# A change to a kernel

A Trainium2 kernel in raw Bass. Each change is traced through the code before it is run; then its result is given, and at the end why.

## The inputs

The reference program's inputs, by name, type and shape:

~~~text
x: float32 [10000, 512]
src: int32 [2500]
dst: int32 [2500]
edge_attr_8: float32 [2500, 8]
edge_weight: float32 [2500]
node_vec: float32 [10000]
L0_gnn_ln_g: float32 [512]
L0_gnn_ln_b: float32 [512]
L0_gnn_Wq: float32 [512, 512]
L0_gnn_bq: float32 [512]
L0_gnn_Wk: float32 [512, 512]
L0_gnn_bk: float32 [512]
L0_gnn_Wv: float32 [512, 512]
L0_gnn_bv: float32 [512]
L0_gnn_W1: float32 [512, 512]
L0_gnn_b1: float32 [512]
L0_gnn_W2: float32 [512, 512]
L0_gnn_b2: float32 [512]
L0_ffn_Wr: float32 [512, 4]
L0_ffn_br: float32 [4]
L0_ffn_Wgate: float32 [4, 512, 4]
L0_ffn_bgate: float32 [4, 4]
L0_ffn_W1: float32 [16, 512, 32]
L0_ffn_W3: float32 [16, 512, 32]
L0_ffn_W2: float32 [16, 32, 512]
L1_gnn_W0_1: float32 [512, 512]
L1_gnn_W1_1: float32 [512, 512]
L1_gnn_b1: float32 [512]
L1_gnn_W0_2: float32 [512, 512]
L1_gnn_W1_2: float32 [512, 512]
L1_gnn_b2: float32 [512]
L1_ffn_router_w: float32 [512, 8]
L1_ffn_w1: float32 [8, 512, 32]
L1_ffn_b1: float32 [8, 32]
L1_ffn_w2: float32 [8, 32, 512]
L1_ffn_b2: float32 [8, 512]
L1_ffn_gamma: float32 [8, 512]
L1_ffn_beta: float32 [8, 512]
~~~

## The kernel

This version passes the check below. Parts that the changes do not touch are left out, as marked.

~~~python
from contextlib import ExitStack
import concourse.bass as bass
from concourse import mybir
F32 = mybir.dt.float32
F32R = mybir.dt.float32r
BF16 = mybir.dt.bfloat16
I32 = mybir.dt.int32
ALU = mybir.AluOpType
ACT = mybir.ActivationFunctionType
X_AXIS = mybir.AxisListType.X
P = 128
D = 512
KC = D // P
N = 10000
NG = 20
T = 4
GR = T * P
NT = NG * T
NPAD = NG * GR
E = 2500
ET = 20
EG = ET // T
EP = ET * P
# ... lines 24 to 29 left out
XS = 4
# ... lines 31 to 36 left out
def ds(a, n):
    return bass.ds(a, n)
# ... lines 39 to 42 left out
def hold(eng):
    eng.nop(nofuse=True)
class Steps:
    def __init__(self, eng, sem, base=0):
        self.eng, self.sem, self.base, self.n = eng, sem, base, 0
    def __call__(self, ins):
        ins.then_inc(self.sem, 1)
        self.n += 1
        return ins
    def settle(self):
        self.eng.wait_ge(self.sem, self.base + self.n)
    def link(self, ins):
        self(ins)
        self.settle()
# ... lines 57 to 61 left out
    def sb(self, name, shape, dt=F32):
        return self.stack.enter_context(self.nc.sbuf_tensor(f"{self.tag}_{name}", shape, dt, side=self.side))
    def ps(self, name):
        return self.stack.enter_context(self.nc.psum_tensor(f"{self.tag}_{name}", [P, D], F32))
    def sem(self, name):
        self.sems.append(self.nc.alloc_semaphore(name=f"{self.tag}_{name}"))
        return self.sems[-1]
# ... lines 69 to 257 left out
def attention_phase(nc, a, k):
    with ExitStack() as stack:
# ... lines 260 to 265 left out
        bias = c.sb("bias", [P, 3, KC])
# ... lines 267 to 278 left out
        with ExitStack() as inner:
# ... lines 280 to 282 left out
            places = ci.sb("places", [P, 3 * ET], I32)
# ... lines 284 to 325 left out
            def _(pool):
# ... lines 327 to 344 left out
                for n, x in enumerate("sd"):
                    pool.wait_ge(chain, 8 * (n + 1))
                    for t in range(ET):
                        pool.indirect_dma_start(k.slots[x][:, :],
                                                bass.IndirectOffsetOnAxis(ap=slot_at[x][:, t:t + 1], axis=0),
                                                own_place[:, t:t + 1], None, bounds_check=NPAD - 1,
                                                oob_is_err=False).then_inc(slots_out, 16)
# ... lines 352 to 441 left out
def project_edges(nc, a, k, stack, hi, lo, bias, headsel, scores, value):
    c = Core(nc, stack, "qkv")
    rows = {x: c.sb(f"rows_{x}", [P, T, D]) for x in "sd"}
    at = {x: c.sb(f"at_{x}", [P, T], I32) for x in "sd"}
    st = {x: c.sb(f"st_{x}", [P, T, 6]) for x in "sd"}
    mv = {x: c.sb(f"mv_{x}", [P, T, 2]) for x in "sd"}
    ve = {x: c.sb(f"ve_{x}", [P, T]) for x in "sd"}
    r1 = {x: c.sb(f"r1_{x}", [P, T]) for x in "sd"}
    r2 = {x: c.sb(f"r2_{x}", [P, T]) for x in "sd"}
    shift = {x: c.sb(f"shift_{x}", [P, T]) for x in "sd"}
# ... lines 452 to 460 left out
    at_made = c.sem("at_made")
    rows_in = {x: [c.sem(f"rows_in_{x}{t}") for t in range(T)] for x in "sd"}
    stats = {x: c.sem(f"stats_{x}") for x in "sd"}
# ... lines 464 to 473 left out
    def gather(pool, g, x):
        n = "sd".index(x)
        pool.wait_ge(turned[x], 4 * g + 4)
        hold(pool)
        pool.tensor_copy(at[x][:], k.rec["s"][:, ds(4 * g, T), n]).then_inc(at_made, 1)
        pool.wait_ge(at_made, 3 * g + n + 1)
        hold(pool)
        for t in range(T):
            pool.indirect_dma_start(rows[x][:, t, :], None, a["x"][:, :],
                                    bass.IndirectOffsetOnAxis(ap=at[x][:, t:t + 1], axis=0),
                                    bounds_check=NPAD - 1, oob_is_err=False).then_inc(rows_in[x][t], 16)
# ... lines 485 to 501 left out
    def statistics(v, g, x):
        s = Steps(v, stats[x], NST * g)
        for t in range(T):
            v.wait_ge(rows_in[x][t], 16 * g + 16)
            hold(v)
            ins = v.bn_stats(st[x][:, t, :], rows[x][:, t, :])
            if t == T - 1:
                s.link(ins)
        for t in range(T):
            if t == 0:
                hold(v)
            ins = v.bn_aggr(mv[x][:, t, :], st[x][:, t, :])
            if t == T - 1:
                s.link(ins)
        var, mean = mv[x][:, :, 1], mv[x][:, :, 0]
        s(v.tensor_scalar(shift[x][:], mean, -1.0, None, ALU.mult))
        s(v.tensor_scalar(ve[x][:], var, 1e-5, None, ALU.add))
        return s
# ... lines 520 to 530 left out
    def split_lo(v, g, x, t, turn):
        v.wait_ge(hi_made[x], 4 * g + t + 1)
        v.tensor_tensor(xl[x][:, :, t * P:t * P + P], tr[turn][:].rearrange("p (c n) -> p c n", n=P),
                        xh[x][:, :, t * P:t * P + P].bitcast(F32), ALU.subtract).then_inc(lo_made[x], 1)
    @block.vector
    def _(v):
        v.sem_inc(k_out, 1)
        v.sem_inc(score_out, 1)
# ... lines 539 to 576 left out
    def norm(act_, g, x, t):
        if t == 0:
            act_.wait_ge(stats[x], NST * g + NST)
# ... lines 580 to 586 left out
    def _(act_):
        act_.sem_inc(v_out, 4)
# ... lines 589 to 593 left out
        def body(g, last):
# ... lines 595 to 607 left out
            for cc in range(KC):
# ... lines 609 to 611 left out
                act_.activation(value[:, cc, ds(g * GR + 1, GR)], pp[cc % 2][:], ACT.Identity,
                                bias=bias[:, 2, cc:cc + 1]).then_inc(v_out, 1)
# ... lines 614 to 630 left out
    def _(pe):
        pe.sem_inc(attr_turned, 1)
        pe.sem_inc(score_done, 2)
        pe.sem_inc(turned["s"], 4)
        pe.sem_inc(turned["d"], 4)
# ... lines 636 to 639 left out
        def body(g, last_group):
# ... lines 641 to 650 left out
            pe.wait_ge(at_made, 3 * g + 3)
# ... lines 652 to 683 left out
def aggregate_values(nc, a, k, stack, hi, lo, headsel2, scores, value):
    c = Core(nc, stack, "agg")
    pen = c.sb("pen", [HEADS, EP + 1])
    best = c.sb("best", [HEADS, EP])
    expo = c.sb("expo", [HEADS, EP])
    ah, al = c.sb("ah", [P, KC, GR], F32R), c.sb("al", [P, KC, GR], F32R)
    out = c.sb("out", [P, 2, D])
    pa = [c.ps(f"pa{n}") for n in range(KC)]
# ... lines 692 to 698 stand in the diff
    @block.vector
    def _(v):
        v.sem_inc(weighted, KC)
        s = Steps(v, chain)
        s.link(v.tensor_scalar(pen[:], same[0:HEADS, :], -1.0, 1e30, ALU.add, ALU.mult))
        s.link(v.tensor_tensor_scan(best[:], pen[:, 0:EP], scores[:], 0.0, ALU.add, ALU.max))
        s.link(v.tensor_tensor_scan(best[:, ::-1], pen[:, EP:0:-1], best[:, ::-1], -1e30, ALU.add, ALU.max))
        s(v.tensor_tensor(scores[:], scores[:], best[:], ALU.subtract))
        v.wait_ge(exp_done, 1)
        s.link(v.tensor_tensor_scan(best[:], same[0:HEADS, 0:EP], expo[:], 0.0, ALU.mult, ALU.add))
        s.link(v.tensor_tensor_scan(best[:, ::-1], same[0:HEADS, EP:0:-1], best[:, ::-1], 0.0, ALU.mult, ALU.max))
# ... lines 710 to 712 left out
        def scan(g, cc):
            v.wait_ge(spread, 4 * g + cc + 1)
            cols = value[:, cc, ds(g * GR + 1, GR)]
# ... lines 716 to 719 left out
        def low(g, cc):
            v.wait_ge(hi_made, 4 * g + cc + 1)
            v.tensor_tensor(al[:, cc, :], value[:, cc, ds(g * GR + 1, GR)], ah[:, cc, :].bitcast(F32),
                            ALU.subtract).then_inc(lo_made, 1)
        def body(g, last):
            for t in range(T):
                if not last:
                    scan(g + 1, t)
                v.wait_ge(row_done, 4 * g + t + 1)
                v.wait_ge(stored[t % 2], 32 * g + 16 * (t // 2) + 16)
                v.tensor_tensor(out[:, t % 2, :], po[t % 2][:], k.b12[:], ALU.add).then_inc(row_out, 1)
# ... lines 731 to 733 left out
        for cc in range(KC):
            scan(0, cc)
        for cc in range(KC):
# ... lines 737 to 741 left out
    def _(act_):
        act_.wait_ge(chain, 4)
        act_.activation(expo[:], scores[:], ACT.Exp).then_inc(exp_done, 1)
        with act_.Fori(0, EG) as g:
            for cc in range(KC):
                act_.wait_ge(summed, 4 * g + cc + 1)
                if cc == 0:
                    act_.wait_ge(row_out, 4 * g + 2)
                act_.activation(ah[:, cc, :], value[:, cc, ds(g * GR + 1, GR)], ACT.Copy).then_inc(hi_made, 1)
    @block.tensor
    def _(pe):
# ... lines 753 to 759 left out
        def body(g, last):
            if not last:
                spread_weights(g + 1)
            for t in range(T):
                pe.wait_ge(row_out, 4 * g + t + 1)
                for cc in range(KC):
# ... lines 766 to 768 left out
                    last = split3(pe, po[t % 2][:], (ah[:, cc, sl], al[:, cc, sl]),
                                  (hi["w12"][:, cc, :], lo["w12"][:, cc, :]), cc == 0, cc == KC - 1)
                last.then_inc(row_done, 1)
# ... lines 772 to 775 left out
    @block.sync
    def _(sp):
# ... lines 778 to 789 stand in the diff
    with ExitStack() as stack:
        c = Core(nc, stack, "d0")
# ... lines 792 to 794 left out
        val = c.sb("val", [P, T, D])
        at = c.sb("at", [P, T], I32)
        xf = c.sb("xf", [P, T, D])
        xh, xl = ([c.sb(f"{n}{i}", [P, KC, GR], F32R) for i in range(2)] for n in ("xh", "xl"))
        logit_t = c.sb("logit_t", [SETS * 4, GR])
        act_out = c.sb("act_out", [P, 2, GR])
# ... lines 801 to 808 stand in the diff
        gain = c.sb("gain", [P, T])
        rbias = c.sb("rbias", [P, SETS * 4])
        before = c.sb("before", [P, 4, 4])
# ... lines 812 to 821 left out
        pa, pc, po = ([c.ps(f"{n}{i}") for i in range(2)] for n in ("pa", "pc", "po"))
# ... lines 823 to 829 left out
        weight_high = [c.sem(f"weight_high{n}") for n in range(4)]
        weight_low = [c.sem(f"weight_low{n}") for n in range(4)]
# ... lines 832 to 838 stand in the diff
        pow_done = [c.sem(f"pow_done{n}") for n in range(3)]
        x0_normed, x1_made, x1_normed, x2_made, y_made = (c.sem(n) for n in ("x0_normed", "x1_made", "x1_normed", "x2_made", "y_made"))
        turned, xh_made, xl_made = (c.sem(n) for n in ("turned", "xh_made", "xl_made"))
        up_done, gate_done, mixed, tanh_done = (c.sem(n) for n in ("up_done", "gate_done", "mixed", "tanh_done"))
        gated, hidden, hh_made, hl_made = (c.sem(n) for n in ("gated", "hidden", "hh_made", "hl_made"))
        down_done, logits_done, logits_out, logits_turned = (
            c.sem(n) for n in ("down_done", "logits_done", "logits_out", "logits_turned"))
        route, exp_done, mix_turned, mix_out = (c.sem(n) for n in ("route", "exp_done", "mix_turned", "mix_out"))
        block = stack.enter_context(nc.Block())
        NSTAT, NROUTE = 4, 25
        def bodies(eng, body):
            body(0, 0)
            with eng.Fori(0, (NG - XS) // XS) as i:
                for c_ in range(1, XS + 1):
                    body(i, c_)
            for c_ in range(NG - XS + 1, NG):
                body(0, c_)
        def in_range(i, c_, ahead):
            return not isinstance(i, int) or 0 <= c_ + ahead < NG
        @block.sync
        def _(sp):
            sp.sem_inc(y_out[0], 16)
            sp.sem_inc(y_out[1], 16)
# ... lines 862 to 865 left out
            def body(i, c_):
# ... lines 867 to 869 left out
                for t in range(T):
                    sp.wait_ge(y_made, 4 * g + t + 1)
                    sp.dma_start(k.y[ds(g * GR + t * P, P), :], y[:, t % 2, :]).then_inc(y_out[t % 2], 16)
# ... lines 873 to 887 left out
            body(0, NG)
# ... lines 889 to 891 left out
        def _(pool):
            s = Steps(pool, consts)
# ... lines 894 to 899 left out
            for m, off in ((expert, 0), (expert2, EXPERTS0 * HID1)):
                s.link(pool.affine_select(out=m[:], in_=m[:], compare_op=ALU.is_ge, fill=0.0, base=off,
                                          pattern=[[1, D]], channel_multiplier=-HID1))
# ... lines 903 to 979 stand in the diff
            hold(v)
            for t in range(T):
                ins = v.bn_aggr(mv[n][:, t, :], st[n][:, t, :])
            s.link(ins)
            s(v.tensor_scalar(shift[n][:], mv[n][:, :, 0], -1.0, None, ALU.mult))
            s(v.tensor_scalar(ve[n][:], mv[n][:, :, 1], 1e-5, None, ALU.add))
        @block.vector
# ... lines 987 to 992 stand in the diff
                v.memset(part[:, :, SETS * 4:P].bitcast(F32), 0.0).then_inc(consts, 1)
            v.memset(parts[:, :, 2 * EXPERTS0:P].bitcast(F32), 0.0).then_inc(consts, 1)
            v.wait_ge(routed_in, 16)
            def split_low(n):
                v.wait_ge(weight_high[n], 1)
                v.tensor_tensor(weights[n][3][:], weights[n][1], weights[n][2][:].bitcast(F32), ALU.subtract)\
                 .then_inc(weight_low[n], 1)
            def front0(i, c_):
                g = i * XS + c_
                v.wait_ge(x_in[c_ % XS], i * 16 + 16 * (c_ // XS + 1))
                if in_range(i, c_, -1):
                    v.wait_ge(x0_normed, 4 * g)
                hold(v)
                statistics(v, g, c_ % XS, 0)
            def front0_end(g):
                v.wait_ge(pow_done[0], g + 1)
                v.tensor_scalar(gain[:], rs[0][:], 1.0, None, ALU.add).then_inc(shift_made[0], 1)
                v.tensor_tensor(shift[0][:], shift[0][:], rs[0][:], ALU.mult).then_inc(shift_made[0], 1)
            def front1(i, c_):
                g = i * XS + c_
                v.wait_ge(x1_made, 4 * g + 4 + 4)
                if in_range(i, c_, -1):
                    v.wait_ge(x1_normed, 4 * g)
                hold(v)
                statistics(v, g, c_ % XS, 1)
            def front1_end(g):
                v.wait_ge(pow_done[1], g + 1)
                v.tensor_tensor(shift[1][:], shift[1][:], rs[1][:], ALU.mult).then_inc(shift_made[1], 1)
            def low(g, n, t):
                v.wait_ge(xh_made, 4 * g + t + 1)
                v.tensor_tensor(xl[n][:, :, t * P:t * P + P], ptr[:].rearrange("p (c n) -> p c n", n=P),
                                xh[n][:, :, t * P:t * P + P].bitcast(F32), ALU.subtract).then_inc(xl_made, 1)
            def chunk(g, cc):
                h = act_out[:, cc % 2, :]
                v.wait_ge(tanh_done, 4 * g + cc + 1)
                v.scalar_tensor_tensor(h, h, 1.0, pa[cc % 2][:], ALU.add, ALU.mult).then_inc(gated, 1)
                v.wait_ge(gated, 8 * g + 2 * cc + 1)
                v.wait_ge(gate_done, 4 * g + cc + 1)
                v.tensor_tensor(h, h, pc[cc % 2][:], ALU.mult).then_inc(gated, 1)
# ... lines 1032 to 1051 stand in the diff
                def link(ins):
                    s.link(ins)
                    if s.n in between:
# ... lines 1055 to 1061 left out
                s(v.tensor_tensor(prob[:], prob[:], total[:].unsqueeze(2).broadcast_to([P, NS, 4]), ALU.subtract))
# ... lines 1063 to 1089 left out
                v.wait_ge(mix_turned, g + 1)
                link(v.tensor_copy(parts[:, :, 0:EXPERTS0], mix[:]))
                s(v.tensor_tensor(parts[:, :, EXPERTS0:2 * EXPERTS0], mix[:], parts[:, :, 0:EXPERTS0].bitcast(F32),
# ... lines 1093 to 1123 stand in the diff
                    back(g, u, 0)
                    back(g, u, 1)
                back(g, u, 2)
                back(g, u, 3)
            front0(0, 0)
# ... lines 1129 to 1147 stand in the diff
        def _(act_):
            def split_high(n):
                act_.wait_ge(weight_in[n], 16)
                act_.activation(weights[n][2][:], weights[n][1], ACT.Copy).then_inc(weight_high[n], 1)
            def norm0(g, u, t):
                if t == 0:
                    act_.wait_ge(shift_made[0], 2 * g + 2)
                act_.activation(x[u][:, t, :], x[u][:, t, :], ACT.Identity, bias=shift[0][:, t:t + 1],
                                scale=gain[:, t:t + 1]).then_inc(x0_normed, 1)
            def norm1(g, u):
                act_.wait_ge(shift_made[1], g + 1)
                for t in range(T):
                    act_.wait_ge(turned, 4 * g + t + 1)
                    act_.activation(xf[:, t, :], x[u][:, t, :], ACT.Identity, bias=shift[1][:, t:t + 1],
                                    scale=rs[1][:, t:t + 1]).then_inc(x1_normed, 1)
# ... lines 1163 to 1166 left out
            def tanh(g, cc):
                act_.wait_ge(up_done, 4 * g + cc + 1)
                act_.wait_ge(hl_made, 4 * g + cc + 1)
                act_.activation(act_out[:, cc % 2, :], pa[cc % 2][:], ACT.Tanh, scale=0.5).then_inc(tanh_done, 1)
            def split(g, cc):
                act_.wait_ge(hidden, 4 * g + cc + 1 + 2)
                if cc == 0:
                    act_.wait_ge(down_done, 4 * g + 4)
                act_.activation(hh[:, cc, :], act_out[:, cc % 2, :], ACT.Copy).then_inc(hh_made, 1)
# ... lines 1176 to 1179 left out
                act_.wait_ge(route, NROUTE * g + 3)
                act_.activation(prob[:], prob[:], ACT.Exp).then_inc(exp_done, 1)
# ... lines 1182 to 1190 stand in the diff
            def body(i, c_):
# ... lines 1192 to 1201 stand in the diff
                if behind:
                    finish(g - 1, u, 0)
                if mid:
                    high(g + 1, n1, 1)
                tanh(g, 1)
                if behind:
                    finish(g - 1, u, 1)
                if front:
                    norm0(g + 2, u2, 0)
                if mid:
                    high(g + 1, n1, 2)
                split(g, 1)
                if front:
                    norm0(g + 2, u2, 1)
                    norm0(g + 2, u2, 2)
                tanh(g, 2)
                if mid:
                    high(g + 1, n1, 3)
                if front:
                    norm0(g + 2, u2, 3)
                if behind:
                    finish(g - 1, u, 2)
                    finish(g - 1, u, 3)
                split(g, 2)
                tanh(g, 3)
                if mid:
                    logits_copy(g + 1)
                split(g, 3)
                if mid:
# ... lines 1231 to 1236 left out
            norm1(0, 0)
            for t in range(T):
                high(0, 0, t)
            split_high(1)
            split_high(2)
# ... lines 1242 to 1247 stand in the diff
        def _(pe):
            pe.sem_inc(turned, 4)
            pe.sem_inc(down_done, 4)
            pe.sem_inc(mix_turned, 1)
# ... lines 1252 to 1289 left out
            def down(g, t, ccs):
                sl = slice(t * P, t * P + P)
                for cc in ccs:
                    if cc == 0:
                        pe.wait_ge(x2_made, 4 * g + t + 1)
                    pe.wait_ge(hl_made, 4 * g + cc + 1 + 2)
                    last = split3(pe, po[t % 2][:], (hh[:, cc, sl], hl[:, cc, sl]),
                                  (w["w2"][0][:, cc, :], w["w2"][1][:, cc, :]), cc == 0, cc == KC - 1)
                    if cc == KC - 1:
                        last.then_inc(down_done, 1)
            def body(i, c_):
                g, n, n1 = i * XS + c_, c_ % 2, (c_ + 1) % 2
                mid = in_range(i, c_, 1)
# ... lines 1303 to 1310 left out
                if mid:
# ... lines 1312 to 1314 left out
                if mid:
                    turn(g + 1, 2)
                up(g, n, 2, "w1", pa, up_done)
                if mid:
# ... lines 1319 to 1322 left out
                if mid:
                    logits(g + 1, n1)
                up(g, n, 3, "w3", pc, gate_done)
                spread(g, 3)
# ... lines 1327 to 1335 stand in the diff
                turn(0, t, True)
            pe.wait_ge(weight_low[3], 1)
# ... lines 1338 to 1342 left out
def messages(nc, k, tag, source, jobs, table, beside=None, empty_rows=False):
    with ExitStack() as stack:
# ... lines 1345 to 1349 left out
        at = c.sb("at", [P, T], I32)
# ... lines 1351 to 1356 left out
        po = [c.ps(f"po{n}") for n in range(2)]
        at_made = c.sem("at_made")
        rows_in = [c.sem(f"rows_in{t}") for t in range(T)]
        scaled, turned, summed, hi_made, lo_made, done, row_out = (
            c.sem(n) for n in ("scaled", "turned", "summed", "hi_made", "lo_made", "done", "row_out"))
# ... lines 1362 to 1366 left out
        def _(pool):
            with pool.Fori(0, EG) as g:
                pool.wait_ge(scaled, 4 * g + 4)
                hold(pool)
                pool.tensor_copy(at[:], k.rec["d"][:, ds(T * g, T), 0]).then_inc(at_made, 1)
                pool.tensor_copy(weights[:], k.rec["d"][:, ds(T * g, T), 2].bitcast(F32)).then_inc(at_made, 1)
                pool.wait_ge(at_made, 2 * g + 2)
                for t in range(T):
                    pool.wait_ge(turned, 4 * g + t + 1)
                    hold(pool)
                    pool.indirect_dma_start(rows[:, t, :], None, source[:, :],
                                            bass.IndirectOffsetOnAxis(ap=at[:, t:t + 1], axis=0),
                                            bounds_check=NPAD - 1, oob_is_err=False).then_inc(rows_in[t], 16)
            if beside:
                beside.constants(pool)
        def copy_row(act_, g, t):
            act_.wait_ge(done, 4 * g + t + 1 + 2)
            act_.wait_ge(stored[t % 2], 32 * g + 16 * (t // 2) + 16)
            act_.activation(out[:, t % 2, :], po[t % 2][:], ACT.Copy).then_inc(row_out, 1)
        @block.scalar
        def _(act_):
            act_.sem_inc(row_out, 2)
            act_.sem_inc(scaled, 4)
            def scale(g, t):
                act_.wait_ge(rows_in[t], 16 * g + 16)
                act_.wait_ge(at_made, 2 * g + 2)
# ... lines 1393 to 1424 left out
        def _(v):
            v.sem_inc(lo_made, 4)
# ... lines 1427 to 1454 left out
        def _(pe):
            pe.sem_inc(turned, 4)
            pe.sem_inc(done, 2)
# ... lines 1458 to 1464 left out
            def product(g, t):
                pe.wait_ge(lo_made, 4 * g + t + 1 + 4)
                pe.wait_ge(row_out, 4 * g + t + 1)
# ... lines 1468 to 1488 left out
        def _(sp):
            sp.sem_inc(stored[0], 16)
            sp.sem_inc(stored[1], 16)
            if empty_rows:
                sp.dma_start(table[EP:EP + P, :], k.zeros[:]).then_inc(zero_rows, 16)
# ... lines 1494 to 1497 left out
            with sp.Fori(0, EG) as g:
                for t in range(T):
                    sp.wait_ge(row_out, 4 * g + t + 3)
# ... lines 1501 to 1505 left out
def conv_phase(nc, a, k):
    with ExitStack() as stack:
# ... lines 1508 to 1512 left out
        at = c.sb("at", [P, T], I32)
        diag = c.sb("diag", [P, NT])
        dg, dg2 = c.sb("dg", [P, T]), c.sb("dg2", [P, T])
        bias = [c.sb(f"bias{n}", [P, D]) for n in range(2)]
        yh, yl, hh, hl = (c.sb(n, [P, 2, D], F32R) for n in ("yh", "yl", "hh", "hl"))
# ... lines 1518 to 1524 left out
        at_made, msg_made, dg_made = c.sem("at_made"), c.sem("msg_made"), c.sem("dg_made")
        y_turned, yh_made, yl_made, one_done, summed, h_made = (
            c.sem(n) for n in ("y_turned", "yh_made", "yl_made", "one_done", "summed", "h_made"))
        h_turned, hh_made, hl_made, two_done, own_made = (
# ... lines 1529 to 1566 left out
        def _(pool):
            with pool.Fori(0, NG) as g:
# ... lines 1569 to 1575 left out
                for t in range(T):
                    pool.indirect_dma_start(msg[:, t, :], None, k.message1[:, :],
                                            bass.IndirectOffsetOnAxis(ap=at[:, t:t + 1], axis=0),
                                            bounds_check=EP - 1, oob_is_err=False).then_inc(msg_in[t], 16)
# ... lines 1580 to 1583 left out
        def low(v, g, t, bank, hi, lo, made, ready):
            v.wait_ge(ready, 4 * g + t + 1)
            v.tensor_tensor(lo[:, t % 2, :], bank[t % 2][:], hi[:, t % 2, :].bitcast(F32), ALU.subtract)\
             .then_inc(made, 1)
# ... lines 1588 to 1712 left out
def expert_weights(nc, a, k, c, ci, x):
# ... lines 1714 to 1727 left out
    mean = ci.sb("mean", [P, 2 * FC1 + 1])
# ... lines 1729 to 1739 left out
        ci.sem(n) for n in ("arrived", "chain", "consts", "turned", "gram_done", "square_done", "zeroed"))
# ... lines 1741 to 1862 left out
    programs.loads, programs.zeros, programs.constants = loads, zeros, constants
# ... lines 1864 to 1873 left out
def dense1_phase(nc, a, k, ex, out):
    with ExitStack() as stack:
# ... lines 1876 to 1879 left out
        at = c.sb("at", [P, T], I32)
# ... lines 1881 to 1885 left out
        hh, hl, qh, ql, ch, cl = (c.sb(n, [P, FC1, GR], F32R) for n in ("hh", "hl", "qh", "ql", "ch", "cl"))
        st, mv = c.sb("st", [P, T, 6]), c.sb("mv", [P, T, 2])
        ve, rs, shift, power_in = (c.sb(n, [P, T]) for n in ("ve", "rs", "shift", "power_in"))
# ... lines 1889 to 1905 left out
        NSTAT, NCOEF, NVAR, NROUTE, EXP_STEP = 4, 9, 7, 13, 3
# ... lines 1907 to 1910 left out
        at_made, relu_done, halved = (c.sem(n) for n in ("at_made", "relu_done", "halved"))
        gains, stats, pow_done, shifted, normed = (c.sem(n) for n in ("gains", "stats", "pow_done", "shifted", "normed"))
        turned, xh_made, xl_made = (c.sem(n) for n in ("turned", "xh_made", "xl_made"))
        small_done, small_out, small_turned = (c.sem(n) for n in ("small_done", "small_out", "small_turned"))
        up_done, hid_made, hh_made, hl_made = (c.sem(n) for n in ("up_done", "hid_made", "hh_made", "hl_made"))
# ... lines 1916 to 1929 left out
        def in_range(i, c_, ahead):
            return not isinstance(i, int) or 0 <= c_ + ahead < NG
# ... lines 1932 to 1966 left out
        def _(pool):
            def gather(i, c_):
                g, n = i * XS + c_, c_ % 2
                if in_range(i, c_, -1):
                    for t in range(T):
                        pool.wait_ge(msg_in[t], 16 * g)
                hold(pool)
                pool.tensor_copy(at[:], k.slot["d"][:, ds(T * g, T)]).then_inc(at_made, 1)
                pool.wait_ge(at_made, g + 1)
                for t in range(T):
                    pool.wait_ge(own_in[n][t], i * 32 + 16 * (c_ // 2 + 1))
                    hold(pool)
                    pool.indirect_dma_start(own[n][:, t, :], None, k.message2[:, :],
                                            bass.IndirectOffsetOnAxis(ap=at[:, t:t + 1], axis=0),
                                            bounds_check=EP + P - 1, compute_op=ALU.add).then_inc(msg_in[t], 16)
            def power(g):
                pool.wait_ge(stats, NSTAT * g + 4)
                pool.tensor_tensor(rs[:], ve[:], k.half_neg[:, 0:T], ALU.pow).then_inc(pow_done, 1)
# ... lines 1985 to 1988 left out
            def low(g, fc, src, hi, lo, ready, made):
                pool.wait_ge(ready, FC1 * g + fc + 1)
                pool.tensor_tensor(lo[:, fc, :], src[:, fc, :], hi[:, fc, :].bitcast(F32), ALU.subtract)\
                    .then_inc(made, 1)
            def finish(g, u, t):
                pool.wait_ge(mul_done, 8 * g + 2 * t + 2 + 16)
                pool.tensor_tensor(xf[u][:, t, :], x3[u][:, t, :], xf[u][:, t, :], ALU.add).then_inc(finished_high, 1)
            def body(i, c_):
                g, uz = i * XS + c_, (c_ - 1) % XS
                front, main, behind = in_range(i, c_, 2), in_range(i, c_, 0), in_range(i, c_, -1)
# ... lines 1999 to 2021 left out
        def _(act_):
# ... lines 2023 to 2050 left out
            def body(i, c_):
                g, n, n1 = i * XS + c_, c_ % 2, (c_ + 1) % 2
                front, mid, main, behind = (in_range(i, c_, ahead) for ahead in (2, 1, 0, -1))
# ... lines 2054 to 2091 left out
        def _(v):
# ... lines 2093 to 2115 left out
            def statistics(i, c_):
                g, u = i * XS + c_, c_ % XS
                s = Steps(v, stats, NSTAT * g)
                v.wait_ge(halved, 4 * g + 4 + 8)
                if in_range(i, c_, -1):
                    v.wait_ge(normed, 4 * g)
                hold(v)
                for t in range(T):
                    ins = v.bn_stats(st[:, t, :], x3[u][:, t, :])
                s.link(ins)
                hold(v)
                for t in range(T):
                    ins = v.bn_aggr(mv[:, t, :], st[:, t, :])
                s.link(ins)
                s(v.tensor_scalar(shift[:], mv[:, :, 0], -1.0, None, ALU.mult))
                s(v.tensor_scalar(ve[:], mv[:, :, 1], 1e-5, None, ALU.add))
# ... lines 2132 to 2137 left out
            def low(g, n, t):
                v.wait_ge(xh_made, 4 * g + t + 1)
                v.tensor_tensor(xl[n][:, :, t * P:t * P + P], ptr[:].rearrange("p (c n) -> p c n", n=P),
                                xh[n][:, :, t * P:t * P + P].bitcast(F32), ALU.subtract).then_inc(xl_made, 1)
# ... lines 2142 to 2207 left out
            def finish(g, u, t):
                v.wait_ge(x_done, 4 * g + t + 1)
                v.tensor_tensor(xf[u][:, t, :], xf[u][:, t, :], pox[t][:], ALU.mult).then_inc(mul_done, 1)
                v.wait_ge(one_done, 4 * g + t + 1)
                v.scalar_tensor_tensor(x3[u][:, t, :], x3[u][:, t, :], middle[u][:, t:t + 1], po1[t][:],
                                       ALU.add, ALU.add).then_inc(mul_done, 1)
                if t == 0:
                    v.wait_ge(mul_done, 8 * g + 2 * t + 2 + 16)
                    v.tensor_tensor(xf[u][:, t, :], x3[u][:, t, :], xf[u][:, t, :], ALU.add).then_inc(finished_low, 1)
            def body(i, c_):
                g, n, n1 = i * XS + c_, c_ % 2, (c_ + 1) % 2
                uz = (c_ - 1) % XS
                front, mid, main, behind = (in_range(i, c_, ahead) for ahead in (2, 1, 0, -1))
# ... lines 2221 to 2272 left out
        def _(pe):
            pe.sem_inc(coef_turned, 1)
# ... lines 2275 to 2289 left out
            def squares(g, alone):
                for fc in range(FC1):
                    pe.wait_ge(ql_made, FC1 * g + fc + 1)
                    for n, q in enumerate((qh, ql)):
                        last = pe.matmul(psm[:], ex.expert[:, fc, :], q[:, fc, :], start=alone and fc == 0 and n == 0,
                                         stop=fc == FC1 - 1 and n == 1, skip_group_check=True)
                last.then_inc(small_done, 1)
# ... lines 2297 to 2317 left out
            def gram(g, fc):
                pe.wait_ge(hl_made, FC1 * g + fc + 1)
# ... lines 2320 to 2348 left out
            def body(i, c_):
                g, n, n1, u1 = i * XS + c_, c_ % 2, (c_ + 1) % 2, (c_ + 1) % XS
                mid, main, behind = (in_range(i, c_, ahead) for ahead in (1, 0, -1))
# ... lines 2352 to 2376 left out
                if behind:
# ... lines 2378 to 2386 left out
def program(nc, a, out):
    def dram(name, shape, dt=F32):
        return nc.dram_tensor(name, shape, dt).ap()
    with ExitStack() as stack:
        c = Core(nc, stack, "net")
# ... lines 2392 to 2399 stand in the diff
        k.slot = {x: c.sb(f"slot_{x}", [P, NT], I32) for x in "sd"}
        k.mean, k.dev = c.sb("mean", [P, NT]), c.sb("dev", [P, NT])
        with ExitStack() as edges:
            ce = Core(nc, edges, "edges")
            k.zeros, k.b12 = ce.sb("zeros", [P, D]), ce.sb("b12", [P, D])
            k.same = {x: ce.sb(f"same_{x}", [P, EP + 1], BF16) for x in "sd"}
# ... lines 2406 to 2457 left out
~~~

## The check

Each version is built for the chip and then run in the instruction-level simulator with its race detector on. The run must end, and the outputs must be finite and agree with the reference within bounds. A version can fail by a data race, a semaphore race, a deadlock, NaN or inf, wrong values, a read of memory that it has not written, or a refusal by the build. The simulator fills memory that was never written with NaN and refuses most reads of bytes that still belong to an earlier tile.

## Change 1, to the kernel above

~~~diff
--- before.py
+++ after.py
@@ -692,7 +692,7 @@
     po = [c.ps(f"po{n}") for n in range(2)]
     chain, exp_done, att_ready = c.sem("chain"), c.sem("exp_done"), c.sem("att_ready")
     spread, weighted, summed, hi_made, lo_made = (c.sem(n) for n in ("spread", "weighted", "summed", "hi_made", "lo_made"))
-    row_done, row_out = c.sem("row_done"), c.sem("row_out")
+    row_done, row_out, empty_rows = c.sem("row_done"), c.sem("row_out"), c.sem("empty_rows")
     stored = [c.sem(f"stored{n}") for n in range(2)]
     same = k.same["s"]
     block = stack.enter_context(nc.Block())
@@ -778,12 +778,14 @@
         for n in range(2):
             sp.sem_inc(stored[n], 16)
         sp.sem_inc(row_out, 2)
+        sp.dma_start(k.values[EP:EP + P, :], k.b12[:]).then_inc(empty_rows, 16)
         with sp.Fori(0, EG) as g:
             for t in range(T):
                 sp.wait_ge(row_out, 4 * g + t + 3)
                 sp.dma_start(k.values[ds(g * GR + t * P, P), :], out[:, t % 2, :]).then_inc(stored[t % 2], 16)
         for n in range(2):
             sp.wait_ge(stored[n], 16 + 16 * ET // 2)
+        sp.wait_ge(empty_rows, 16)
 def chunks(source):
     return source.rearrange("(c p) n -> p c n", p=P)
 def dense0_phase(nc, a, k):
@@ -801,8 +803,10 @@
         hh, hl = (c.sb(n, [P, KC, GR], F32R) for n in ("hh", "hl"))
         wr_in = c.sb("wr_in", [P, KC, SETS * 4])
         y = c.sb("y", [P, 2, D])
-        st = [c.sb(f"st{n}", [P, T, 6]) for n in range(3)]
-        mv = [c.sb(f"mv{n}", [P, T, 2]) for n in range(3)]
+        st = [c.sb(f"st{n}", [P, T, 6]) for n in range(2)]
+        mv = [c.sb(f"mv{n}", [P, T, 2]) for n in range(2)]
+        row_sum, less_mean, square_sum = (c.sb(n, [P, T]) for n in ("row_sum", "less_mean", "square_sum"))
+        squared = c.sb("squared", [P, T, D], BF16)
         ve = [c.sb(f"ve{n}", [P, T]) for n in range(3)]
         rs = [c.sb(f"rs{n}", [P, T]) for n in range(3)]
         shift = [c.sb(f"shift{n}", [P, T]) for n in range(3)]
@@ -832,7 +836,7 @@
         x_in = [c.sem(f"x_in{n}") for n in range(XS)]
         val_in = [c.sem(f"val_in{n}") for n in range(T)]
         y_out = [c.sem(f"y_out{n}") for n in range(2)]
-        at_made, val_made = c.sem("at_made"), c.sem("val_made")
+        at_made, means_made, squares_made = c.sem("at_made"), c.sem("means_made"), c.sem("squares_made")
         stats = [c.sem(f"stats{n}") for n in range(3)]
         shift_made = [c.sem(f"shift_made{n}") for n in range(2)]
         dev_made = c.sem("dev_made")
@@ -903,77 +907,48 @@
                 s.link(pool.affine_select(out=m[:], in_=m[:], compare_op=ALU.is_ge, fill=0.0,
                                           base=HID1 - 1 - off, pattern=[[-1, D]], channel_multiplier=HID1))
             def power(g, n):
-                pool.wait_ge(stats[n], NSTAT * g + 4 if n < 2 else 5 * g + 4)
+                pool.wait_ge(stats[n], NSTAT * g + 4 if n < 2 else 2 * g + 1)
                 pool.tensor_tensor(rs[n][:], ve[n][:], k.half_neg[:, 0:T], ALU.pow).then_inc(pow_done[n], 1)
+            def places(g):
+                for t in range(T):
+                    pool.wait_ge(val_in[t], 16 * g)
+                hold(pool)
+                pool.tensor_copy(at[:], k.slot["s"][:, ds(T * g, T)]).then_inc(at_made, 1)
+                pool.wait_ge(at_made, g + 1)
             def gather(g, t):
-                if t == 0:
-                    pool.wait_ge(x1_made, 4 * g + 4)
-                    hold(pool)
-                    pool.tensor_copy(at[:], k.slot["s"][:, ds(T * g, T)]).then_inc(at_made, 1)
-                pool.tensor_tensor(val[:, t, :], k.b12[:], k.zeros[:], ALU.add).then_inc(val_made, 1)
-                pool.wait_ge(val_made, 4 * g + t + 1)
-                pool.wait_ge(at_made, g + 1)
+                pool.wait_ge(x1_made, 4 * g + t + 1)
                 hold(pool)
                 pool.indirect_dma_start(val[:, t, :], None, k.values[:, :],
                                         bass.IndirectOffsetOnAxis(ap=at[:, t:t + 1], axis=0),
-                                        bounds_check=EP - 1, oob_is_err=False).then_inc(val_in[t], 16)
-            def add(g, u, t):
-                pool.wait_ge(x0_normed, 4 * g + t + 1)
-                pool.wait_ge(val_in[t], 16 * g + 16)
-                pool.tensor_tensor(x[u][:, t, :], x[u][:, t, :], val[:, t, :], ALU.add).then_inc(x1_made, 1)
-            def low(g, cc):
-                if cc == 0:
-                    pool.wait_ge(down_done, 4 * g + 4)
-                pool.wait_ge(hh_made, 4 * g + cc + 1)
-                pool.tensor_tensor(hl[:, cc, :], act_out[:, cc % 2, :], hh[:, cc, :].bitcast(F32), ALU.subtract)\
-                    .then_inc(hl_made, 1)
+                                        bounds_check=EP + P - 1, oob_is_err=False).then_inc(val_in[t], 16)
             def body(i, c_):
-                g, u2 = i * XS + c_, (c_ + 2) % XS
-                front = in_range(i, c_, 2)
+                g = i * XS + c_
+                if in_range(i, c_, 1):
+                    power(g + 1, 1)
+                if in_range(i, c_, 2):
+                    power(g + 2, 0)
                 if in_range(i, c_, -1):
                     power(g - 1, 2)
-                if front:
-                    power(g + 2, 0)
-                low(g, 0)
-                if front:
-                    add(g + 2, u2, 0)
-                    add(g + 2, u2, 1)
-                low(g, 1)
-                if front:
-                    add(g + 2, u2, 2)
-                    add(g + 2, u2, 3)
-                low(g, 2)
-                if front:
-                    power(g + 2, 1)
                 if in_range(i, c_, 3):
-                    gather(g + 3, 0)
-                low(g, 3)
-                if in_range(i, c_, 3):
-                    gather(g + 3, 1)
-                    gather(g + 3, 2)
-                    gather(g + 3, 3)
-            pool.sem_inc(hl_made, 2)
+                    places(g + 3)
+                    for t in range(T):
+                        gather(g + 3, t)
             pool.sem_inc(x1_made, 4)
-            gather(0, 0)
-            gather(0, 1)
+            pool.tensor_copy(at[:], k.slot["s"][:, 0:T]).then_inc(at_made, 1)
+            pool.wait_ge(at_made, 1)
+            for t in range(T):
+                gather(0, t)
             power(0, 0)
-            gather(0, 2)
-            gather(0, 3)
-            for t in range(T):
-                add(0, 0, t)
             power(1, 0)
             power(0, 1)
-            for t in range(T):
-                gather(1, t)
-            for t in range(T):
-                add(1, 1, t)
-            power(1, 1)
-            for t in range(T):
-                gather(2, t)
+            for g in (1, 2):
+                places(g)
+                for t in range(T):
+                    gather(g, t)
             bodies(pool, body)
             power(NG - 1, 2)
         def statistics(v, g, u, n):
-            s = Steps(v, stats[n], (NSTAT if n < 2 else 5) * g)
+            s = Steps(v, stats[n], NSTAT * g)
             for t in range(T):
                 ins = v.bn_stats(st[n][:, t, :], x[u][:, t, :])
             s.link(ins)
@@ -987,6 +962,7 @@
         def _(v):
             v.sem_inc(hidden, 2)
             v.sem_inc(x2_made, 2)
+            v.sem_inc(hl_made, 2)
             v.wait_ge(consts, 8)
             v.tensor_tensor(expert_r[:], expert[:], expert2[:], ALU.add).then_inc(consts, 1)
             for part in wr:
@@ -1032,20 +1008,41 @@
                 v.wait_ge(gated, 8 * g + 2 * cc + 2)
                 v.wait_ge(mixed, 4 * g + cc + 1)
                 v.tensor_tensor(h, h, pmix[:], ALU.mult).then_inc(hidden, 1)
+            def add(g, u, t):
+                v.wait_ge(x0_normed, 4 * g + t + 1)
+                v.wait_ge(val_in[t], 16 * g + 16)
+                v.tensor_tensor(x[u][:, t, :], x[u][:, t, :], val[:, t, :], ALU.add).then_inc(x1_made, 1)
+            def low_hidden(g, cc):
+                if cc == 0:
+                    v.wait_ge(down_done, 4 * g + 4)
+                v.wait_ge(hh_made, 4 * g + cc + 1)
+                v.tensor_tensor(hl[:, cc, :], act_out[:, cc % 2, :], hh[:, cc, :].bitcast(F32), ALU.subtract)\
+                 .then_inc(hl_made, 1)
             def back(g, u, t):
                 v.wait_ge(down_done, 4 * g + t + 1 + 4)
-                v.tensor_tensor(x[u][:, t, :], x[u][:, t, :], po[t % 2][:], ALU.add).then_inc(x2_made, 1)
-            def back_stats(i, c_):
+                if t == 0 and not (isinstance(g, int) and g == 0):
+                    v.wait_ge(means_made, 2 * g)
+                v.scalar_tensor_tensor(x[u][:, t, :], x[u][:, t, :], 1.0, po[t % 2][:], ALU.mult, ALU.add,
+                                       accum_out=row_sum[:, t:t + 1]).then_inc(x2_made, 1)
+            def back_mean(i, c_):
                 g = i * XS + c_
                 v.wait_ge(x2_made, 4 * g + 4 + 2)
                 if in_range(i, c_, -1):
+                    v.wait_ge(squares_made, 4 * g)
+                    v.wait_ge(stats[2], 2 * g)
+                hold(v)
+                v.tensor_scalar(less_mean[:], row_sum[:], -1.0 / D, None, ALU.mult).then_inc(means_made, 1)
+                v.tensor_scalar(k.mean[:, ds(T * g, T)], row_sum[:], 1.0 / D, None, ALU.mult).then_inc(means_made, 1)
+            def back_variance(i, c_):
+                g = i * XS + c_
+                v.wait_ge(squares_made, 4 * g + 4)
+                if in_range(i, c_, -1):
                     v.wait_ge(y_made, 4 * g)
-                hold(v)
-                statistics(v, g, c_ % XS, 2)
-                v.tensor_copy(k.mean[:, ds(T * g, T)], mv[2][:, :, 0])
+                    v.wait_ge(dev_made, g)
+                v.tensor_scalar(ve[2][:], square_sum[:], 1.0 / D, 1e-5, ALU.mult, ALU.add).then_inc(stats[2], 1)
             def back_end(g):
                 v.wait_ge(pow_done[2], g + 1)
-                v.tensor_tensor(shift[2][:], shift[2][:], rs[2][:], ALU.mult).then_inc(stats[2], 1)
+                v.tensor_tensor(shift[2][:], less_mean[:], rs[2][:], ALU.mult).then_inc(stats[2], 1)
                 v.tensor_tensor(k.dev[:, ds(T * g, T)], ve[2][:], rs[2][:], ALU.mult).then_inc(dev_made, 1)
             def routing(g, between):
                 s = Steps(v, route, NROUTE * g)
@@ -1093,31 +1090,44 @@
                                   ALU.subtract))
                 assert s.n == NROUTE
             def body(i, c_):
-                g, u, n1 = i * XS + c_, c_ % XS, (c_ + 1) % 2
+                g, u, u2, n1 = i * XS + c_, c_ % XS, (c_ + 2) % XS, (c_ + 1) % 2
                 front, mid, behind = in_range(i, c_, 2), in_range(i, c_, 1), in_range(i, c_, -1)
                 if behind:
-                    back_stats(i, c_ - 1)
+                    back_mean(i, c_ - 1)
+                if mid:
+                    front1(i, c_ + 1)
+                    front1_end(g + 1)
+                chunk(g, 0)
                 if behind:
-                    back_end(g - 1)
-                chunk(g, 0)
+                    back_variance(i, c_ - 1)
                 if mid:
                     low(g + 1, n1, 0)
                 if front:
                     front0(i, c_ + 2)
+                low_hidden(g, 0)
                 if mid:
                     low(g + 1, n1, 1)
                 if front:
                     front0_end(g + 2)
+                if behind:
+                    back_end(g - 1)
                 chunk(g, 1)
                 if mid:
                     low(g + 1, n1, 2)
+                low_hidden(g, 1)
+                if mid:
                     low(g + 1, n1, 3)
+                if front:
+                    add(g + 2, u2, 0)
                 chunk(g, 2)
                 if front:
-                    front1(i, c_ + 2)
+                    add(g + 2, u2, 1)
+                    add(g + 2, u2, 2)
+                low_hidden(g, 2)
                 chunk(g, 3)
                 if front:
-                    front1_end(g + 2)
+                    add(g + 2, u2, 3)
+                low_hidden(g, 3)
                 if mid:
                     routing(g + 1, {10: lambda: back(g, u, 0), 18: lambda: back(g, u, 1)})
                 else:
@@ -1129,19 +1139,22 @@
             front0_end(0)
             split_low(0)
             front0(0, 1)
+            front0_end(1)
+            for t in range(T):
+                add(0, 0, t)
             front1(0, 0)
-            front0_end(1)
             front1_end(0)
             split_low(3)
             for t in range(T):
                 low(0, 0, t)
             split_low(1)
             split_low(2)
-            front1(0, 1)
+            for t in range(T):
+                add(1, 1, t)
             routing(0, {})
-            front1_end(1)
             bodies(v, body)
-            back_stats(0, NG - 1)
+            back_mean(0, NG - 1)
+            back_variance(0, NG - 1)
             back_end(NG - 1)
             v.wait_ge(dev_made, NG)
         @block.scalar
@@ -1182,9 +1195,17 @@
             def mix_copy(g):
                 act_.wait_ge(mix_turned, g + 2)
                 act_.activation(mix_t[:], ptr[0:2 * EXPERTS0, :], ACT.Copy).then_inc(mix_out, 1)
+            def squares(i, c_):
+                g, u = i * XS + c_, c_ % XS
+                act_.wait_ge(means_made, 2 * g + 1)
+                if in_range(i, c_, -1):
+                    act_.wait_ge(squares_made, 4 * g)
+                for t in range(T):
+                    act_.activation(squared[:, t, :], x[u][:, t, :], ACT.Square, bias=less_mean[:, t:t + 1],
+                                    accum_out=square_sum[:, t:t + 1]).then_inc(squares_made, 1)
             def finish(g, u, t):
                 if t == 0:
-                    act_.wait_ge(stats[2], 5 * g + 5)
+                    act_.wait_ge(stats[2], 2 * g + 2)
                 act_.wait_ge(y_out[t % 2], 32 * g + 16 * (t // 2) + 16)
                 act_.activation(y[:, t % 2, :], x[u][:, t, :], ACT.Identity, bias=shift[2][:, t:t + 1],
                                 scale=rs[2][:, t:t + 1]).then_inc(y_made, 1)
@@ -1192,10 +1213,12 @@
                 g, n1 = i * XS + c_, (c_ + 1) % 2
                 u, u1, u2 = (c_ - 1) % XS, (c_ + 1) % XS, (c_ + 2) % XS
                 front, mid, behind = in_range(i, c_, 2), in_range(i, c_, 1), in_range(i, c_, -1)
+                if behind:
+                    squares(i, c_ - 1)
+                tanh(g, 0)
+                mix_copy(g)
                 if mid:
                     norm1(g + 1, u1)
-                tanh(g, 0)
-                mix_copy(g)
                 if mid:
                     high(g + 1, n1, 0)
                 split(g, 0)
@@ -1242,6 +1265,7 @@
             logits_copy(0)
             softmax_exp(0)
             bodies(act_, body)
+            squares(0, NG - 1)
             for t in range(T):
                 finish(NG - 1, (NG - 1) % XS, t)
         @block.tensor
@@ -1327,9 +1351,9 @@
                 if mid:
                     turn_logits(g + 1)
                 down(g, 0, (0, 1, 2))
-                down(g, 1, (0, 1, 2))
+                down(g, 1, (0, 1))
                 down(g, 0, (3,))
-                down(g, 1, (3,))
+                down(g, 1, (2, 3))
                 down(g, 2, range(KC))
                 down(g, 3, range(KC))
             for t in range(T):
@@ -2392,8 +2416,8 @@
         k = Tables()
         k.rec_s, k.rec_d = dram("rec_s", [EP + 1, REC_S], I32), dram("rec_d", [EP + 1, REC_D], I32)
         k.slots = {x: dram(f"slots_{x}", [NPAD, 1], I32) for x in "sd"}
-        k.values, k.message1 = (dram(n, [EP, D]) for n in ("values", "message1"))
-        k.message2 = dram("message2", [EP + P, D])
+        k.message1 = dram("message1", [EP, D])
+        k.values, k.message2 = (dram(n, [EP + P, D]) for n in ("values", "message2"))
         k.y, k.h, k.own = (dram(n, [NPAD, D]) for n in ("y", "h", "own"))
         k.ident, k.ones = c.sb("ident", [P, P]), c.sb("ones", [P, P])
         k.half_neg = c.sb("half_neg", [P, 32])
~~~

### Trace

1. The hunks, in order.
- aggregate_values: new semaphore `empty_rows`; sync writes `k.values[EP:EP + P]` from `k.b12` and waits for 16 at the end.
- dense0 buffers: `st`, `mv` shrink to two sets; new `row_sum`, `less_mean`, `square_sum` [P, T] and `squared` [P, T, D] BF16; `val_made` is replaced by `means_made`, `squares_made`.
- GpSimd: `add`, `low` and the prefill of `val` go; new `places`, new `gather` with bound EP+P-1; new order of powers.
- Vector: gains `sem_inc(hl_made, 2)`, `add`, `low_hidden`, `accum_out` in `back`, `back_mean`, `back_variance`; body and prologue reordered.
- Scalar: gains `squares`; norm1 moves behind tanh(g, 0) and mix_copy; finish waits 2g+2.
- Tensor: `down(g, 1, ...)` split as (0, 1), (2, 3). DRAM: `values` has EP+P = 2688 rows.

2. Does the empty-row DMA race with the row stores? Stores reach rows 0..2559 (g=4, t=3 ends at 2560); the new one writes 2560..2687. It has its own semaphore, waited for at 16. The bound is now 2687, the last row of `values`. The fill values of `k.slot["s"]` come from left-out lines, as does the load of `k.b12`; nothing printed contradicts either.

3. Is `x1_made` counted right across two engines? GpSimd adds 4 first. gather(0, t) waits t+1 and passes. add(0, 0, t) on Vector waits `val_in[t]` >= 16, which follows the gather, so Vector's increments follow the 4. gather(1, 0) waits 5 = 4 plus add(0, 0), the last reader of `val[:, 0, :]`. front1(0) waits 8, after four adds. gather(19, 3) waits 80 = 4 + 4·19. These agree.

4. Is `at` safe? places(g) waits `val_in[t]` >= 16g on all four, so the gathers of g-1 have landed in full; then `at_made` >= g+1 precedes the next gather. For g=0 the direct copy and `wait_ge(at_made, 1)` do the same.

5. Is `hl_made` consistent? 2 at the start; tanh(0, 0) and tanh(0, 1) wait 1 and 2; tanh(0, 2) waits 3, the result of low_hidden(0, 0), which frees `act_out` half 0. `down` waits 4g+cc+3. Closed by those counts.

6. Are the new statistics buffers protected?
- `row_sum`: back(1, ., 0) waits `means_made` >= 2, both reads of step 0.
- `less_mean`: back_mean(1) waits `squares_made` >= 4 and `stats[2]` >= 2, so squares(0) and back_end(0) are finished with it.
- `square_sum`: squares(1) waits `means_made` >= 3, raised after that `stats[2]` wait, which covers back_variance(0).
- `ve[2]` and `shift[2]`: back_variance waits `y_made` 4g and `dev_made` g.
For g=19 the tail calls back_mean, squares and back_variance match: 39, 80, 39. `scalar_tensor_tensor` in `back` reads one PSUM tensor only, which the Trainium skill on PSUM permits for VectorE.

7. Do the queues make progress? body(0, 0): behind is False, mid and front True. Vector: front1(1) waits `x1_made` >= 12 (add(1, 1, t) gave it), front1_end(1) needs GpSimd power(1, 1), first in its body. Then chunk(0, 0), low(1, 1, 0), front0(2), low_hidden(0, 0), low(1, 1, 1), front0_end(2). Scalar: tanh(0, 0), mix_copy(0), norm1(1), high(1, ., 0), split(0, 0), high(1, ., 1), tanh(0, 1). No finish is in the way, so body 0 has no cycle in the printed lines.

8. body with g=1 (i=0, c_=1): behind is now True. Vector up to its chunk 1:
back_mean(0), front1(2), front1_end(2), chunk(1, 0), back_variance(0), low(2, 0, 0), front0(3), low_hidden(1, 0), low(2, 0, 1), front0_end(3), back_end(0), chunk(1, 1).
Scalar: squares(0), tanh(1, 0), mix_copy(1), norm1(2), high(2, 0, 0), split(1, 0), then the unchanged lines `finish(g - 1, u, 0)` and `high(g + 1, n1, 1)`, then tanh(1, 1).

9. What does finish(0, u, 0) need? `act_.wait_ge(stats[2], 2 * g + 2)` with g=0: 2. Who raises `stats[2]`? back_variance(0) once, to 1. The second increment is only in `back_end`: `v.tensor_tensor(shift[2][:], less_mean[:], rs[2][:], ALU.mult).then_inc(stats[2], 1)`. So finish(0, ., 0) holds Scalar until Vector runs back_end(0).

10. What stands before back_end(0) on Vector? low(2, 0, 1), with `v.wait_ge(xh_made, 4 * g + t + 1)` at g=2, t=1: 10. `xh_made` has 4 from group 0, 4 from group 1, and 1 from high(2, 0, 0): 9. The tenth comes from high(2, 0, 1), which Scalar has behind finish(0, ., 0). The body of `high` is left out, yet its count is fixed: low(0, 0, t) needs t+1 and reads `xh` made by high(0, 0, t), one increment each.

11. Could either engine pass the other? The Trainium skill on PSUM states that the ScalarE and VectorE queues are strict FIFO, and a wait holds what follows it. So Vector waits at low(2, 0, 1) for high(2, 0, 1), Scalar waits at finish(0, ., 0) for back_end(0), and each is behind the other. Before the change back_end(g-1) stood at the head of Vector's body, ahead of every low(g+1), so finish was free early; the move past low(g+1, n1, 1) closes the ring.

12. Can another engine raise either count? GpSimd's power(0, 2) waits `stats[2]` >= 1 and raises only `pow_done[2]`. Tensor raises neither `xh_made` nor `stats[2]` in any printed line, and its new split of `down` touches neither wait. The ring stands.

13. Does anything fail sooner? In body 0 and the prologue all printed counts agree, and the new SBUF is small: about 4 KiB for `squared`. What remains unseen is the fill of `slot["s"]`, which would show first in group data, and the builder's view of `accum_out`. The ring in the g=1 body depends on no timing and is met on every schedule, so the forecast is that the run stops there with Vector and Scalar waiting on each other.

Verdict before the run: it deadlocks (chance of passing: 3 in 100).

### Result

The version deadlocked.

~~~text
DeadlockException: Deadlock detected!
simulate(): machine quiescent with 38 timeline(s) still parked — deadlock:
  core 0 I-14878: parked on SemWait { wait: SyncWait { sync_type: semaphore, id: 140, ant_name: Some("d0_y_made"), wait_mode: sem_ge_reg, wait_value: None, wait_reg: Some("SP_tmp_2749") }, receive_overhead_ns: 0 }
  core 0 I-14935: parked on SemWait { wait: SyncWait { sync_type: semaphore, id: 129, ant_name: Some("d0_stats2"), wait_mode: sem_ge_reg, wait_value: None, wait_reg: Some("Activation_tmp_5369") }, receive_overhead_ns: 4 }
  core 0 I-3173: parked on SemWait { wait: SyncWait { sync_type: semaphore, id: 137, ant_name: Some("d0_x1_made"), wait_mode: sem_ge_reg, wait_value: None, wait_reg: Some("Pool_tmp_3170") }, receive_overhead_ns: 8 }
  core 0 I-3811: parked on SemWait { wait: SyncWait { sync_type: semaphore, id: 142, ant_name: Some("d0_xh_made"), wait_mode: sem_ge_reg, wait_value: None, wait_reg: Some("DVE_tmp_3742") }, receive_overhead_ns: 7 }
  core 0 I-6302: parked on SemWait { wait: SyncWait { sync_type: semaphore, id: 143, ant_name: Some("d0_xl_made"), wait_mode: sem_ge_reg, wait_value: None, wait_reg: Some("PE_tmp_6274") }, receive_overhead_ns: 29 }
[cut]
~~~

## Trying a fix

Steps 9 to 11 found this ring: Activation is parked on `d0_stats2` (value 2), DVE on `d0_xh_made` (value 10). `back_end(g - 1)` must precede `low(g + 1, n1, 1)`, yet follow `front0`, because GpSimd's `power(g + 2, 0)` stands before `power(g - 1, 2)`.

~~~diff
--- before.py
+++ after.py
@@ -1105,4 +1105,6 @@
                 if front:
                     front0(i, c_ + 2)
+                if behind:
+                    back_end(g - 1)
                 low_hidden(g, 0)
                 if mid:
@@ -1110,6 +1112,4 @@
                 if front:
                     front0_end(g + 2)
-                if behind:
-                    back_end(g - 1)
                 chunk(g, 1)
                 if mid:
~~~

At g=1, GpSimd's two earlier powers have their inputs from `front1(2)` and `front0(3)`, so `power(0, 2)` runs and `back_end(0)` raises `stats[2]` to 2 before Vector asks for the tenth `xh_made`. Buffers keep their waits, and no count or space total changes. The risk is a hidden fault in what the ring cut off: the values from `accum_out`, the empty rows of `values`, or the left-out sync lines. The order of waits looks closed. Chance of passing: 84 in 100.

The patched version passed the check.

The run confirms that the patch cures the fault; the patched version was not run on a chip. "`back_end(g - 1)` must precede `low(g + 1, n1, 1)`" holds only while Scalar keeps `finish(g - 1, u, 0)` ahead of `high(g + 1, n1, 1)`. Vector now waits for `pow_done[2]` before `low_hidden(g, 0)`, `low(g + 1, n1, 1)` and `front0_end(g + 2)`.

## Why change 1 failed

Two in-order queues stall when each holds, behind its own wait, the increment that the other awaits. The rule comes from the code's counts plus the Trainium skill on PSUM, which calls both queues strict FIFO. Before the change the same finish order was safe, because `back_end(g - 1)` preceded every `low(g + 1, ...)` in Vector's body. A chip would hang too (not run).

The trace in hindsight. The forecast of a deadlock was right. Steps 9 to 11 decided it, and they hold. Step 10 inferred the increment of `high`, whose lines are left out, from the wait in `low`; the parked `d0_xh_made` wait supports it. The message names the two semaphores but prints no wait value; 2 and 10 are the counts of steps 9 and 10. Step 2 left open the fill of `k.slot["s"]` and the load of `k.b12`, and step 13 the builder's view of `accum_out`. The patched version keeps these parts and passed, which settles them for this check only.

To carry over. When an instruction that raises a semaphore is moved later in one engine's body, list every wait that now precedes its increment. Check that the producers of those waits do not sit behind a wait for that increment on another in-order queue, directly or through further queues. Here the first trip to check is the first one where `behind` is true.
